# A change to a kernel

A Trainium2 kernel in raw Bass. Each change is traced through the code before it is run; then its result is given, and at the end why.

## The inputs

The reference program's inputs, by name, type and shape:

~~~text
x: float32 [16, 112, 256]
ctx_1024: float32 [16, 375, 256]
mask_1x1xSxS2_if1: int32 [1, 1, 112, 375]
mask_BxS2_bf1: bool [16, 375]
L0_attn_Wqkv: float32 [256, 768]
L0_attn_bqkv: float32 [768]
L0_attn_Wproj: float32 [256, 256]
L0_attn_bproj: float32 [256]
L0_attn_gamma: float32 []
L0_xattn_W_q: float32 [256, 256]
L0_xattn_W_k: float32 [256, 256]
L0_xattn_W_v: float32 [256, 256]
L0_xattn_W_o: float32 [256, 256]
L0_ffn_gate_w: float32 [256, 8]
L0_ffn_gate_b: float32 [8]
L0_ffn_w1: float32 [8, 256, 1024]
L0_ffn_b1: float32 [8, 1024]
L0_ffn_w2: float32 [8, 1024, 256]
L0_ffn_b2: float32 [8, 256]
L0_ffn_ws1: float32 [256, 1024]
L0_ffn_bs1: float32 [1024]
L0_ffn_ws2: float32 [1024, 256]
L0_ffn_bs2: float32 [256]
L1_attn_Wq: float32 [256, 256]
L1_attn_bq: float32 [256]
L1_attn_Wk: float32 [256, 256]
L1_attn_bk: float32 [256]
L1_attn_Wv: float32 [256, 256]
L1_attn_bv: float32 [256]
L1_attn_Wo: float32 [256, 256]
L1_attn_bo: float32 [256]
L1_attn_J_attn: float32 [16, 16, 16]
L1_attn_lambda_attn: float32 []
L1_xattn_W_q: float32 [256, 256]
L1_xattn_b_q: float32 [256]
L1_xattn_W_kv: float32 [256, 512]
L1_xattn_b_kv: float32 [512]
L1_xattn_W_o: float32 [256, 256]
L1_xattn_b_o: float32 [256]
L1_ffn_q_w: float32 [1024, 256]
L1_ffn_k_w: float32 [1024, 256]
L1_ffn_v_w: float32 [64, 256, 128]
L1_ffn_o_w: float32 [64, 128, 256]
L1_ffn_sel_v_w: float32 [64, 256]
L1_ffn_sel_o_w: float32 [64, 256]
L1_ffn_route_scale: float32 [1]
~~~

## The kernel

This version passes the check below. Parts that the changes do not touch are left out, as marked.

~~~python
from contextlib import ExitStack
import concourse.bass as bass
from concourse import mybir
F32 = mybir.dt.float32
F32R = mybir.dt.float32r
U8 = mybir.dt.uint8
I32 = mybir.dt.int32
ALU = mybir.AluOpType
ACT = mybir.ActivationFunctionType
AX = mybir.AxisListType
B, T, D = 16, 112, 256
TOK = B * T
P = 128
DC = D // P
S2 = 375
KT, KP = 3, 125
CB = 4
NC = B // CB
CT = CB * T
H, HD = 16, 16
EPS = 1e-5
NEG = 4.0e9
ds = bass.ds
# ... lines 24 to 34 left out
    def sb(self, name, shape, dt=F32):
        return self.stack.enter_context(self.nc.sbuf_tensor(f"{self.name}_{name}", shape, dt))
# ... lines 37 to 40 left out
    def sem(self, name):
        self.sems.append(self.nc.alloc_semaphore(f"{self.name}_{name}"))
        return self.sems[-1]
    def block(self):
        return self.stack.enter_context(self.nc.Block())
class Chain:
    def __init__(self, engine, sem, base=0):
        self.engine, self.sem, self.base, self.n = engine, sem, base, 0
    def link(self, instruction, passed=None):
        self.n += 1
        instruction.then_inc(self.sem, 1)
        if passed is None:
            self.engine.wait_ge(self.sem, self.base + self.n)
        else:
            wait_apart(self.engine, passed, (self.sem, self.base + self.n))
def wait(engine, sem, count):
    if not isinstance(count, int) or count > 0:
        engine.wait_ge(sem, count)
def wait_apart(engine, passed, *waits):
    for sem, count in waits:
        wait(engine, sem, count)
    if not all(isinstance(count, int) for sem, count in waits):
# ... lines 63 to 67 left out
def rows(ap, n):
    return ap.rearrange("(a n) -> a n", a=1).broadcast_to([n, ap.shape[0]])
def column(ap, m):
    return ap[m * P:(m + 1) * P].rearrange("(p a) -> p a", a=1)
def stage_load(nc, x_in, x, xt, ident):
    with Stage(nc, "load") as s:
        ps = s.banks("ps", 4)
        loaded, ident_zero, ident_ready = s.sem("loaded"), s.sem("ident_zero"), s.sem("ident_ready")
        transposed, xt_ready = s.sem("transposed"), s.sem("xt_ready")
        block = s.block()
        @block.sync
        def _(sp):
            sp.dma_start(x[:], x_in.rearrange("b t d -> t b d")).then_inc(loaded, 16)
        @block.gpsimd
        def _(pool):
            pool.memset(ident[:], 0.0).then_inc(ident_zero, 1)
            pool.wait_ge(ident_zero, 1)
            pool.affine_select(out=ident[:], in_=ident[:], compare_op=ALU.not_equal, fill=1.0, base=0,
                               pattern=[[-1, P]], channel_multiplier=1).then_inc(ident_ready, 1)
        @block.tensor
        def _(pe):
            pe.wait_ge(loaded, 16)
            pe.wait_ge(ident_ready, 1)
            for c in range(NC):
                for d in range(DC):
                    n = c * DC + d
                    if n >= 4:
                        pe.wait_ge(xt_ready, n - 3)
                    for j in range(CB):
                        last = nc.tensor.transpose(ps[:, n % 4, j * T:(j + 1) * T],
                                                   x[:, c * CB + j, d * P:(d + 1) * P], ident[0:T, 0:T])
                    last.then_inc(transposed, 1)
        @block.scalar
        def _(act):
            for n in range(NC * DC):
                c, d = n // DC, n % DC
                act.wait_ge(transposed, n + 1)
                nc.scalar.copy(xt[:, d, c * CT:(c + 1) * CT], ps[:, n % 4, 0:CT]).then_inc(xt_ready, 1)
def stage_decay_attention(nc, x, xt, ident, Wqkv, bqkv, Wproj, bproj, gamma):
    with Stage(nc, "decay") as s:
# ... lines 108 to 133 left out
        ps = s.banks("ps", 8)
# ... lines 135 to 137 left out
        xs_ready, qk_done, v_done, qk_ready = (s.sem(n) for n in ("xs_ready", "qk_done", "v_done", "qk_ready"))
        chain = s.sem("chain")
        s_done, shifted, exped, normed = s.sem("s_done"), s.sem("shifted"), s.sem("exped"), s.sem("normed")
# ... lines 141 to 143 left out
        block = s.block()
        CHAIN = 12
        @block.sync
        def _(sp):
            sp.dma_start(w[:], Wqkv.rearrange("(c p) n -> p c n", p=P)).then_inc(w_loaded, 16)
            sp.dma_start(wp[:], Wproj.rearrange("(c p) n -> p c n", p=P)).then_inc(w_loaded, 16)
            for m in range(4):
                sp.dma_start(qk_bias[:, m:m + 1], column(bqkv, m)).then_inc(w_loaded, 16)
            sp.dma_start(v_bias[:], rows(bqkv[2 * D:3 * D], T)).then_inc(w_loaded, 16)
            sp.dma_start(y_bias[:], rows(bproj, T)).then_inc(w_loaded, 16)
            sp.dma_start(gam[:], rows(gamma, T)).then_inc(gam_loaded, 16)
        @block.gpsimd
        def _(pool):
            c = Chain(pool, pool_chain)
            pool.memset(half[:], -0.5).then_inc(half_ready, 1)
            c.link(pool.iota(power[:], pattern=[[-1, T]], base=0, channel_multiplier=1,
                             allow_small_or_imprecise_dtypes=True))
# ... lines 161 to 163 left out
            pool.affine_select(out=mask[:], in_=mask[:], compare_op=ALU.is_ge, fill=0.0, base=0,
                               pattern=[[-1, T]], channel_multiplier=1).then_inc(mask_ready, 1)
# ... lines 166 to 274 left out
def stage_cross_attention(nc, name, x, xt, ident, ctx, weights, transposed, biases, mask, mask_by_batch):
    with Stage(nc, name) as s:
# ... lines 277 to 313 left out
        ps = s.banks("ps", 8)
# ... lines 315 to 324 left out
        s_done, s_max, exped, t_done = (s.sem(n) for n in ("s_done", "s_max", "exped", "t_done"))
# ... lines 326 to 328 left out
        xn_ready, xt_done, xt_ready, chain = (s.sem(n) for n in ("xn_ready", "xt_done", "xt_ready", "chain"))
# ... lines 330 to 333 left out
        block = s.block()
# ... lines 335 to 445 left out
        def _(pe):
# ... lines 447 to 498 left out
            def values(b, parity, h):
                wait_turned_read(pe, b, h)
                if h == 0:
                    wait(pe, o_read, b)
                r = h % 4 * 32
                for t in range(KT):
                    last = nc.tensor.matmul(ps[r:r + 32, OUT, h // 4 * T:(h // 4 + 1) * T], vv[parity][:, t, h, :],
                                            pt[:, h % NB, t * T:(t + 1) * T], start=t == 0, stop=t == KT - 1)
                last.then_inc(pv_done, 1)
# ... lines 508 to 557 left out
        def _(act):
# ... lines 559 to 580 left out
            def exponent(b, parity, h):
                act.wait_ge(s_max, b * H + h + 1)
                wait(act, t_done, b * H + h - NB + 1)
                nc.scalar.activation(pr[:, h % NB, :], sc[:, h % NB, :], ACT.Exp, bias=mn[parity][:, h:h + 1],
                                     scale=-1.0, accum_out=rs[parity][:, h:h + 1]).then_inc(exped, 1)
# ... lines 586 to 589 left out
            def tail(b, part):
# ... lines 591 to 597 left out
                else:
                    act.wait_ge(xt_done, b + 1)
                    nc.scalar.copy(xt[:, :, ds(b * T, T)], ps[:, TAIL, 0:DC * T].rearrange("p (a b) -> p a b", a=DC))\
                        .then_inc(xt_ready, 1)
            TAIL_AT = {5: 0, 9: 1, 15: 2}
            FRONT_AT = {0: 0, 1: 1, 4: 2, 5: 3, 7: 4}
            def batch(b, parity, first, last):
# ... lines 605 to 616 stand in the diff
                        tail(b - 1, TAIL_AT[i])
            for u in range(ACT_UNITS):
                front(0, 0, u)
# ... lines 620 to 626 left out
        def _(dve):
            pre = Chain(dve, chain)
# ... lines 629 to 661 left out
            def maximum(b, parity, h):
                wait_apart(dve, dve_passed, (s_done, b * H + h + 1), (exped, b * H + h - NB + 1))
                mask_of = masked[parity if mask_by_batch else 0]
                nc.vector.tensor_tensor_reduce(out=sc[:, h % NB, :], in0=ps[0:T, SCORES + h % 2, 0:S2], in1=mask_of[:],
                                               scale=-0.25, scalar=3e38, op0=ALU.add, op1=ALU.min,
# ... lines 667 to 716 left out
def stage_coupled_attention(nc, x, xt, ident, weights, biases, J, lam):
    with Stage(nc, "coupled") as s:
# ... lines 719 to 721 left out
        HP = P // HD
# ... lines 723 to 756 left out
        ps = s.banks("ps", 8)
# ... lines 758 to 761 left out
        xs_ready, qk_done, v_done, j_done = (s.sem(n) for n in ("xs_ready", "qk_done", "v_done", "j_done"))
        qk_ready, tanh_ready, v_ready, qj_ready, k_ready = (s.sem(n) for n in ("qk_ready", "tanh_ready", "v_ready", "qj_ready", "k_ready"))
        s_done, shifted, exped, summed, t_done, pt_ready, pv_done = (
            s.sem(n) for n in ("s_done", "shifted", "exped", "summed", "t_done", "pt_ready", "pv_done"))
        o_read, t1_done, otok_ready, t2_done = (s.sem(n) for n in ("o_read", "t1_done", "otok_ready", "t2_done"))
        o_ready, y_done, var_ready, rstd_ready = (s.sem(n) for n in ("o_ready", "y_done", "var_ready", "rstd_ready"))
        xn_ready, xt_done, xt_ready, chain = (s.sem(n) for n in ("xn_ready", "xt_done", "xt_ready", "chain"))
        CHAIN = G + 5
        LOADS = 11 + H
        block = s.block()
# ... lines 772 to 792 left out
        def _(pool):
# ... lines 794 to 800 left out
            c.link(pool.affine_select(out=head_mask[:], in_=head_mask[:], compare_op=ALU.is_ge, fill=0.0, base=0,
                                      pattern=[[-HD, HP]], channel_multiplier=1))
            pool.affine_select(out=head_mask[:], in_=head_mask[:], compare_op=ALU.is_ge, fill=0.0, base=HD - 1,
                               pattern=[[HD, HP]], channel_multiplier=-1).then_inc(const_ready, 1)
# ... lines 805 to 815 left out
        def _(pe):
# ... lines 817 to 864 left out
            def values(b, parity, g):
                pe.wait_ge(pt_ready, b * G + g + 1)
                if g == 0:
                    wait(pe, o_read, b)
                    pe.wait_ge(v_ready, b + 1)
                for j in range(GH):
                    last = nc.tensor.matmul(ps[j * 32:j * 32 + 32, OUT, g * T:(g + 1) * T], vv[parity][:, g * GH + j, :],
                                            pt[:, g % NB, j, :], start=True, stop=True)
                last.then_inc(pv_done, 1)
# ... lines 874 to 898 left out
            def steps(b, parity, first, last):
# ... lines 900 to 923 left out
        def _(act):
# ... lines 925 to 928 left out
            def front(b, parity, u):
# ... lines 930 to 946 left out
                else:
                    act.wait_ge(j_done, b + 1)
                    nc.scalar.activation(qj[parity][:].rearrange("p a b -> p (a b)"), bank0[:, 0:DC * T], ACT.Identity,
                                         scale=lam4[:]).then_inc(qj_ready, 1)
            bank0 = ps[:, FRONT, :]
            def exponent(b, g):
                act.wait_ge(shifted, b * G + g + 1)
                wait(act, t_done, b * G + g - NB + 1)
                wait(act, summed, b * G + g - NB + 1)
                nc.scalar.activation(pr[:, g % NB], sc[:, g % NB], ACT.Exp, scale=0.25).then_inc(exped, 1)
# ... lines 957 to 996 left out
        def _(dve):
# ... lines 998 to 1022 left out
            def tail(b, parity, part, ch):
                if part == 0:
                    dve.wait_ge(summed, b * G + G)
                    ch.link(nc.vector.reciprocal(ri[:], rs[parity][:]))
                    dve.wait_ge(t1_done, b + 1)
                    nc.vector.tensor_tensor(otok[:], ps[0:T, TAIL, :].rearrange("p (h e) -> p h e", e=32)[:, :, 0:HD],
                                            ri[:].unsqueeze(2).broadcast_to([T, H, HD]), ALU.mult).then_inc(otok_ready, 1)
# ... lines 1030 to 1036 left out
                else:
                    dve.wait_ge(rstd_ready, b + 1)
                    wait(dve, x_stored, b)
                    nc.vector.tensor_scalar(xn[:], y[:], mv[:, 0:1], rstd[:], ALU.subtract, ALU.mult).then_inc(xn_ready, 1)
# ... lines 1041 to 1060 left out
            ch = Chain(dve, chain, B * CHAIN - 5)
            for part in range(3):
                tail(B - 1, 1, part, ch)
def split_tokens(nc, s, act, dve, xt, xh, xl, high_ready, low_ready):
    for c in range(NC):
        cols = slice(c * CT, (c + 1) * CT)
        if act is not None:
            nc.scalar.copy(xh[:, :, cols], xt[:, :, cols]).then_inc(high_ready, 1)
        if dve is not None:
            dve.wait_ge(high_ready, c + 1)
            nc.vector.tensor_sub(xl[:, :, cols], xt[:, :, cols], xh[:, :, cols].bitcast(F32)).then_inc(low_ready, 1)
def top_two(nc, chain, ramp, values, best, second, sel1, sel2, work, groups, E):
    def wide(v):
# ... lines 1074 to 1086 stand in the diff
        gb = s.sb("gb", [T, E])
        b2_all = s.sb("b2_all", [E + 1, D])
        ramp = s.sb("ramp", [T, E])
        logits = s.sb("logits", [T, B, E])
        best, second, work, share, rest = (s.sb(n, [T, B]) for n in ("best", "second", "work", "share", "rest"))
        sel1, sel2 = (s.sb(n, [T, B, E]) for n in ("sel1", "sel2"))
        comb = s.sb("comb", [T, B, E + 1])
        ps = s.banks("ps", 8)
        loaded, ramp_ready, logits_done, chain_sem = (s.sem(n) for n in ("loaded", "ramp_ready", "logits_done", "chain"))
        gap_ready, exped, comb_ready, turned, comb_t_ready, bias_done, acc_ready = (
            s.sem(n) for n in ("gap_ready", "exped", "comb_ready", "turned", "comb_t_ready", "bias_done", "acc_ready"))
        block = s.block()
        @block.sync
        def _(sp):
            sp.dma_start(gw[:], gate_w.rearrange("(c p) e -> p c e", p=P)).then_inc(loaded, 16)
            sp.dma_start(gb[:], rows(gate_b, T)).then_inc(loaded, 16)
            sp.dma_start(b2_all[0:E, :], b2).then_inc(loaded, 16)
            sp.dma_start(b2_all[E:E + 1, :], bs2.rearrange("(a n) -> a n", a=1)).then_inc(loaded, 16)
        @block.gpsimd
        def _(pool):
            pool.iota(ramp[:], pattern=[[-1, E]], base=E, channel_multiplier=0,
                      allow_small_or_imprecise_dtypes=True)
            pool.memset(comb[:], 1.0).then_inc(ramp_ready, 1)
        @block.tensor
        def _(pe):
            pe.wait_ge(loaded, 64)
# ... lines 1113 to 1116 left out
            last.then_inc(logits_done, 1)
# ... lines 1118 to 1131 left out
        def _(act):
            act.wait_ge(gap_ready, 1)
            nc.scalar.activation(share[:], work[:], ACT.Exp).then_inc(exped, 1)
            for c in range(NC):
                act.wait_ge(turned, c + 1)
                nc.scalar.copy(comb_t[:, c * CT:(c + 1) * CT], ps[0:E + 1, 1 + c, 0:CT]).then_inc(comb_t_ready, 1)
        @block.vector
        def _(dve):
            c = Chain(dve, chain_sem)
            dve.wait_ge(ramp_ready, 1)
            dve.wait_ge(loaded, 64)
# ... lines 1143 to 1149 stand in the diff
            c.link(nc.vector.reciprocal(rest[:], rest[:]))
            c.link(nc.vector.tensor_mul(share[:], share[:], rest[:]))
            c.link(nc.vector.tensor_tensor(sel1[:], sel1[:], rest[:].unsqueeze(2).broadcast_to([T, B, E]), ALU.mult))
            c.link(nc.vector.tensor_tensor(sel2[:], sel2[:], share[:].unsqueeze(2).broadcast_to([T, B, E]), ALU.mult))
            nc.vector.tensor_add(comb[:, :, 0:E], sel1[:], sel2[:]).then_inc(comb_ready, 1)
            for n in range(NC * DC):
                dve.wait_ge(bias_done, n + 1)
                cols = slice(n // DC * CT, (n // DC + 1) * CT)
                nc.vector.tensor_add(acc[:, n % DC, cols], ps[:, 5 + n % 2, 0:CT], xt[:, n % DC, cols]).then_inc(acc_ready, 1)
def stage_moe(nc, x, xt, ident, w1, b1, w2, ws1, bs1, ws2, comb_t, acc, E, HID):
    HT = HID // P
    with Stage(nc, "moe") as s:
        xh, xl = (s.sb(n, [P, DC, TOK], F32R) for n in ("xh", "xl"))
# ... lines 1163 to 1171 left out
        gate = s.sb("gate", [P, 2, CT])
# ... lines 1173 to 1175 left out
        ps = s.banks("ps", 8)
# ... lines 1177 to 1179 left out
        x_high, x_low, up_done, gelu_done, chain, h_ready, down_done = (
            s.sem(n) for n in ("x_high", "x_low", "up_done", "gelu_done", "chain", "h_ready", "down_done"))
# ... lines 1182 to 1184 left out
        block = s.block()
# ... lines 1186 to 1198 left out
        def _(sp):
            sp.dma_start(w1_raw[:], ws1.rearrange("(c p) n -> p c n", p=P)).then_inc(w_loaded, 16)
            sp.dma_start(w2_raw[:], ws2.rearrange("(m p) n -> p m n", p=P)).then_inc(w_loaded, 16)
            sp.dma_start(b1_rows[0:E * HT, :], b1.rearrange("e (m p) -> (e m) p", p=P)).then_inc(b_loaded, 16)
            sp.dma_start(b1_rows[E * HT:(E + 1) * HT, :], bs1.rearrange("(m p) -> m p", p=P)).then_inc(b_loaded, 16)
            with sp.Fori(0, E) as e:
                sp.wait_ge(w_low, e * PIECES + PIECES)
                sp.dma_start(w1_raw[:].unsqueeze(1), w1[ds(e, 1)].rearrange("a (c p) n -> p a c n", p=P)).then_inc(w_loaded, 16)
                sp.dma_start(w2_raw[:].unsqueeze(1), w2[ds(e, 1)].rearrange("a (m p) n -> p a m n", p=P)).then_inc(w_loaded, 16)
        @block.gpsimd
        def _(pool):
            pool.memset(ones[:], 1.0).then_inc(ones_ready, 1)
# ... lines 1211 to 1326 left out
def stage_moe_norm(nc, x, xt, ident, acc):
    with Stage(nc, "moenorm") as s:
# ... lines 1329 to 1333 left out
        ps = s.banks("ps", 8)
        turned, chain, half_ready, var_ready, rstd_ready, x_ready, xt_done, xt_ready = (
            s.sem(n) for n in ("turned", "chain", "half_ready", "var_ready", "rstd_ready", "x_ready", "xt_done", "xt_ready"))
        block = s.block()
# ... lines 1338 to 1340 left out
        def _(pool):
            pool.memset(half[:], -0.5).then_inc(half_ready, 1)
            pool.wait_ge(half_ready, 1)
            for c in range(NC):
                pool.wait_ge(var_ready, c + 1)
                pool.tensor_tensor(rstd[:, c * CB:(c + 1) * CB], var[:, c * CB:(c + 1) * CB],
                                   half[:, c * CB:(c + 1) * CB], ALU.pow).then_inc(rstd_ready, 1)
# ... lines 1348 to 1362 left out
        def _(act):
            for c in range(NC):
                for k in range(DC):
                    act.wait_ge(xt_done, c * DC + k + 1)
                    nc.scalar.copy(xt[:, k, c * CT:(c + 1) * CT], ps[:, 2 * c + k, 0:CT]).then_inc(xt_ready, 1)
        @block.vector
        def _(dve):
# ... lines 1370 to 1382 left out
            def scale(c):
                dve.wait_ge(rstd_ready, c + 1)
                for b in range(c * CB, c * CB + CB):
                    last = nc.vector.tensor_scalar(x[:, b, :], token_major(b), mv[:, b, 0:1], rstd[:, b:b + 1],
                                                   ALU.subtract, ALU.mult)
                last.then_inc(x_ready, 1)
            for c in range(NC):
                statistics(c)
# ... lines 1391 to 1422 stand in the diff
            pe.wait_ge(sel_ready, 1)
            for b in range(B):
                for k in range(DC):
                    last = nc.tensor.matmul(ps[0:T, b // CB, b % CB * P:(b % CB + 1) * P], xt[:, k, b * T:(b + 1) * T],
                                            sel[:, k, :], start=k == 0, stop=k == DC - 1)
                if b % CB == CB - 1:
                    last.then_inc(logits_done, 1)
        @block.scalar
# ... lines 1431 to 1463 stand in the diff
        vw = [[s.sb(f"vw{b}{i}", [P, DC, E * PW], F32R) for i in range(2)] for b in range(2)]
        ow = [[s.sb(f"ow{b}{i}", [P, E, D], F32R) for i in range(2)] for b in range(2)]
        qkw = [s.sb(f"qkw{i}", [P, DC, 2 * P], F32R) for i in range(2)]
        qk = s.sb("qk", [P, 2, TOK])
# ... lines 1468 to 1474 stand in the diff
        pr = s.sb("pr", [T, CB, T])
        pt = s.sb("pt", [T, CB, T])
        rs = s.sb("rs", [T, CB])
# ... lines 1478 to 1489 stand in the diff
            head(0, 0, True, False)
            with engine.Fori(0, (HS - 2) // 2) as i:
                head(i * 2 + 1, 1, False, False)
                head(i * 2 + 2, 0, False, False)
            head(HS - 1, 1, False, True)
            drain()
        def chunk_of(h, b):
            c, step = b // CB - 1, b % CB
            return h * NC + c, c % NC, step
        def v_pieces(parity):
            return [(v_raw[:, k].rearrange("p e d -> p (e d)"), vw[parity][0][:, k, :], vw[parity][1][:, k, :])
                    for k in range(DC)]
# ... lines 1502 to 1507 stand in the diff
            def load_v(h):
                for k in range(DC):
                    sp.dma_start(v_raw[:, k], v_w[ds(h * E, E), k * P:(k + 1) * P, :].rearrange("e p d -> p e d"))\
                        .then_inc(v_loaded, 16)
            def load_qk(h):
                sp.dma_start(qk_raw[:, 0, :], q_w[ds(h * PW, PW)]).then_inc(qk_loaded, 16)
# ... lines 1514 to 1519 stand in the diff
            with sp.Fori(1, HS) as h:
                sp.wait_ge(vw_low, h * DC)
                load_v(h)
                sp.wait_ge(qkw_turned, h)
# ... lines 1524 to 1532 stand in the diff
                for k in range(DC):
                    for n in range(2):
                        last = nc.tensor.transpose(ps[:, QUERIES, k * 2 * P + n * P:k * 2 * P + (n + 1) * P],
                                                   qk_raw[:, n, k * P:(k + 1) * P], ident[:])
                last.then_inc(qkw_turned, 1)
            def queries(h, c):
                pe.wait_ge(qkw_low, h + 1)
                for n in range(2):
                    wait(pe, qk_ready, (h * NC + c) * 2 + n - 1)
                    for k in range(DC):
                        last = split_product(nc, ps[:, QUERIES + n, 0:CT], [a[:, k, n * P:(n + 1) * P] for a in qkw],
                                             [a[:, k, c * CT:(c + 1) * CT] for a in (xh, xl)], k == 0, k == DC - 1)
                    last.then_inc(qk_done, 1)
            def values(h, parity, b):
                slot = h * B + b
                if b == 0:
                    pe.wait_ge(vw_low, h * DC + DC)
                for n in range(2):
                    wait(pe, (v_dve, v_act)[n], slot)
                    for k in range(DC):
                        last = split_product(nc, ps[0:T, VALUES + n, :], [a[:, k, b * T:(b + 1) * T] for a in (xh, xl)],
                                             [a[:, k, n * EH * PW:(n + 1) * EH * PW] for a in vw[parity]],
                                             k == 0, k == DC - 1)
                    last.then_inc(values_done, 1)
            def outputs(h, parity, b):
# ... lines 1558 to 1560 left out
                if b == 0:
                    pe.wait_ge(ow_low, h * 2 + 2)
# ... lines 1563 to 1567 left out
            def attend(chunk, c, step):
                if step == 0:
                    pe.wait_ge(qk_ready, chunk * 2 + 2)
                    wait(pe, shifted, chunk)
# ... lines 1572 to 1575 left out
                    last.then_inc(s_done, 1)
                elif step == 1:
                    pe.wait_ge(exped, chunk + 1)
                    wait(pe, ct_low, chunk)
# ... lines 1580 to 1582 left out
                elif step == 2:
                    pe.wait_ge(pt_ready, chunk + 1)
                    pe.wait_ge(v_ready, (chunk + 1) * CB)
# ... lines 1586 to 1589 left out
            def head(h, parity, first, last):
                for b in range(B):
                    if not first or b >= CB:
                        attend(*chunk_of(h, b))
# ... lines 1594 to 1597 left out
                    values(h, parity, b)
                    if not first:
                        outputs(h - 1, 1 - parity, b)
            def drain():
                for b in range(B):
                    if b < CB:
                        attend(*chunk_of(HS, b))
                    outputs(HS - 1, 1, b)
            turn_weights(0)
# ... lines 1607 to 1613 stand in the diff
            def weights_turned(h):
                act.wait_ge(qkw_turned, h + 1)
                nc.scalar.copy(qkw[0][:].rearrange("p a b -> p (a b)"), ps[:, QUERIES, :]).then_inc(qkw_high, 1)
            def queries(h, c):
# ... lines 1618 to 1632 stand in the diff
                    act.wait_ge(shifted, chunk + 1)
                    wait(act, t_done, chunk)
                    wait(act, summed, chunk)
                    nc.scalar.activation(pr[:], sc[:], ACT.Exp, scale=SCALE).then_inc(exped, 1)
                elif step == 1:
                    act.wait_ge(t_done, chunk + 1)
                    wait(act, c_done, chunk)
                    nc.scalar.copy(pt[:].rearrange("p a b -> p (a b)"), ps[0:T, TURNED, 0:CT]).then_inc(pt_ready, 1)
                elif step == 2:
                    act.wait_ge(c_done, chunk + 1)
                    nc.scalar.copy(cth[:, c * CT:(c + 1) * CT], ps[:, TURNED, 0:CT]).then_inc(ct_high, 1)
            def head(h, parity, first, last):
                for b in range(B):
                    if not first or b >= CB:
                        attend(*chunk_of(h, b))
                    if b == QK_AT and not last:
# ... lines 1649 to 1655 stand in the diff
                        raw, high, low = v_pieces(1 - parity)[V_AT[b]]
                        nc.scalar.copy(high, raw).then_inc(vw_high, 1)
                    if b in O_AT:
                        if O_AT[b] == 0:
                            act.wait_ge(o_loaded, h * 16 + 16)
                        raw, high, low = o_pieces(parity)[O_AT[b]]
                        nc.scalar.copy(high, raw).then_inc(ow_high, 1)
            def drain():
                for b in range(CB):
                    attend(*chunk_of(HS, b))
            weights_turned(0)
# ... lines 1667 to 1673 stand in the diff
            def weights_turned(h):
# ... lines 1675 to 1685 stand in the diff
                dve.wait_ge(v_act, slot + 1)
                nc.vector.reduce_sum(v[:, b, :], vt[:, b % 2].rearrange("p e d -> p d e"), axis=AX.X).then_inc(v_ready, 1)
            def outputs(h, b, pairs):
                slot = h * B + b
                for n in pairs:
                    dve.wait_ge(out_done, slot * EH + n + 1)
                    for i in range(2):
                        e = 2 * n + i
                        dve.wait_ge(out_step, slot * E + e + 4)
# ... lines 1695 to 1701 stand in the diff
                    bank = ps[0:T, SCORES, 0:CT].rearrange("p (a b) -> p a b", a=CB)
                    nc.vector.reduce_max(mx[:], bank, axis=AX.X).then_inc(mx_ready, 1)
                    dve.wait_ge(mx_ready, chunk + 1)
                    wait(dve, exped, chunk)
                    nc.vector.tensor_tensor(sc[:], bank, mx[:].unsqueeze(2).broadcast_to([T, CB, T]), ALU.subtract)\
                        .then_inc(shifted, 1)
                elif step == 1:
                    dve.wait_ge(exped, chunk + 1)
                    nc.vector.reduce_sum(rs[:], pr[:], axis=AX.X).then_inc(summed, 1)
# ... lines 1711 to 1733 stand in the diff
                        outputs(h - 1, b, (0, 1))
                    values_sum(h, b)
                    if not first:
                        outputs(h - 1, b, (2, 3))
                    if b in V_AT and not last:
                        raw, high, low = v_pieces(1 - parity)[V_AT[b]]
                        dve.wait_ge(vw_high, h * DC + DC + V_AT[b] + 1)
                        nc.vector.tensor_sub(low, raw, high.bitcast(F32)).then_inc(vw_low, 1)
                    if b in O_AT:
                        raw, high, low = o_pieces(parity)[O_AT[b]]
                        dve.wait_ge(ow_high, h * 2 + O_AT[b] + 1)
                        nc.vector.tensor_sub(low, raw, high.bitcast(F32)).then_inc(ow_low, 1)
# ... lines 1746 to 1752 stand in the diff
            dve.sem_inc(out_step, 4)
            weights_turned(0)
            over_heads(dve, head, drain)
def stage_final_norm(nc, x, out):
    with Stage(nc, "final") as s:
# ... lines 1758 to 1762 left out
        half_ready, chain, var_ready, rstd_ready, y_ready, stored = (
            s.sem(n) for n in ("half_ready", "chain", "var_ready", "rstd_ready", "y_ready", "stored"))
        block = s.block()
        @block.gpsimd
        def _(pool):
            pool.memset(half[:], -0.5).then_inc(half_ready, 1)
            pool.wait_ge(half_ready, 1)
            for c in range(NC):
                part = slice(c * CB, (c + 1) * CB)
                pool.wait_ge(var_ready, c + 1)
                pool.tensor_tensor(rstd[:, part], var[:, part], half[:, part], ALU.pow).then_inc(rstd_ready, 1)
# ... lines 1774 to 1792 left out
        def _(sp):
            for c in range(NC):
                part = slice(c * CB, (c + 1) * CB)
                sp.wait_ge(y_ready, c + 1)
                sp.dma_start(out[part].rearrange("b t d -> t b d"), x[:, part, :]).then_inc(stored, 16)
            sp.wait_ge(stored, 16 * NC)
# ... lines 1799 to 1801 left out
        block = s.block()
        @block.sync
        def _(sp):
            sp.dma_start(out.rearrange("b t d -> t b d"), x[:]).then_inc(stored, 16)
            sp.wait_ge(stored, 16)
def build(nc, i, out, stages=(1, 2, 3, 4, 5, 6)):
    with Stage(nc, "all") as s:
        x = s.sb("x", [T, B, D])
        xt = s.sb("xt", [P, DC, TOK])
        ident = s.sb("ident", [P, P])
# ... lines 1812 to 1819 left out
        if 3 in stages:
            E, _, HID = i["L0_ffn_w1"].shape
            with Stage(nc, "experts") as f:
                comb_t = f.sb("comb_t", [E + 1, TOK])
                acc = f.sb("acc", [P, DC, TOK])
                stage_moe_routes(nc, x, xt, ident, i["L0_ffn_gate_w"], i["L0_ffn_gate_b"], i["L0_ffn_b2"],
                                 i["L0_ffn_bs2"], comb_t, acc, E)
                stage_moe(nc, x, xt, ident, i["L0_ffn_w1"], i["L0_ffn_b1"], i["L0_ffn_w2"], i["L0_ffn_ws1"],
                          i["L0_ffn_bs1"], i["L0_ffn_ws2"], comb_t, acc, E, HID)
                stage_moe_norm(nc, x, xt, ident, acc)
        if 4 in stages:
            stage_coupled_attention(nc, x, xt, ident, [i["L1_attn_W" + n] for n in "qkvo"],
                                    [i["L1_attn_b" + n] for n in "qkvo"], i["L1_attn_J_attn"],
                                    i["L1_attn_lambda_attn"])
        if 5 in stages:
            kv, kvb = i["L1_xattn_W_kv"], i["L1_xattn_b_kv"]
            stage_cross_attention(nc, "cross1", x, xt, ident, i["ctx_1024"],
                                  [i["L1_xattn_W_q"], kv[:, 0:D], kv[:, D:2 * D], i["L1_xattn_W_o"]], [False] * 4,
                                  [i["L1_xattn_b_q"], kvb[0:D], kvb[D:2 * D], i["L1_xattn_b_o"]],
                                  i["mask_BxS2_bf1"], True)
        if 6 in stages:
            HE, _, PW = i["L1_ffn_v_w"].shape
# ... lines 1842 to 1852 stand in the diff
_INS = [
    "x", "ctx_1024", "mask_1x1xSxS2_if1", "mask_BxS2_bf1", "L0_attn_Wqkv", "L0_attn_bqkv", "L0_attn_Wproj",
    "L0_attn_bproj", "L0_attn_gamma", "L0_xattn_W_q", "L0_xattn_W_k", "L0_xattn_W_v", "L0_xattn_W_o",
# ... lines 1856 to 1858 left out
    "L1_xattn_W_kv", "L1_xattn_b_kv", "L1_xattn_W_o", "L1_xattn_b_o", "L1_ffn_q_w", "L1_ffn_k_w", "L1_ffn_v_w",
    "L1_ffn_o_w", "L1_ffn_sel_v_w", "L1_ffn_sel_o_w", "L1_ffn_route_scale",
]
def kernel(**inputs):
    import numpy as _np
    import concourse.bacc as _bacc
    from concourse import mybir as _mybir
    from concourse.bass_utils import run_bass_kernel_spmd as _run
# ... lines 1867 to 1877 left out
~~~

## The check

Each version is built for the chip and then run in the instruction-level simulator with its race detector on. The run must end, and the outputs must be finite and agree with the reference within bounds. A version can fail by a data race, a semaphore race, a deadlock, NaN or inf, wrong values, a read of memory that it has not written, or a refusal by the build. The simulator fills memory that was never written with NaN and refuses most reads of bytes that still belong to an earlier tile.

## Change 1, to the kernel above

~~~diff
--- before.py
+++ after.py
@@ -605,12 +605,12 @@
                 for i in range(H):
                     if not first and TAIL_AT.get(i) == 0:
                         tail(b - 1, 0)
-                    exponent(b, parity, i)
                     if (i - EL) % 2 == 1:
                         if i >= EL:
                             evacuate(b, i - EL)
                         elif not first:
                             evacuate(b - 1, i - EL + H)
+                    exponent(b, parity, i)
                     if not last and i in FRONT_AT:
                         front(b + 1, 1 - parity, FRONT_AT[i])
                     if not first and TAIL_AT.get(i, 0) > 0:
@@ -1074,13 +1074,19 @@
         return v[:].unsqueeze(2).broadcast_to([T, groups, E])
     for n, (top, sel) in enumerate(((best, sel1), (second, sel2))):
         chain.link(nc.vector.reduce_max(top[:], values[:], axis=AX.X))
+        yield
         chain.link(nc.vector.tensor_tensor(sel[:], values[:], wide(top), ALU.is_equal))
+        yield
         chain.link(nc.vector.tensor_tensor(sel[:], sel[:], ramp[:].unsqueeze(1).broadcast_to([T, groups, E]), ALU.mult))
+        yield
         chain.link(nc.vector.reduce_max(work[:], sel[:], axis=AX.X))
+        yield
         chain.link(nc.vector.tensor_tensor(sel[:], sel[:], wide(work), ALU.is_equal))
+        yield
         if n == 0:
             chain.link(nc.vector.scalar_tensor_tensor(out=values[:], in0=sel[:], scalar=-3e38, in1=values[:],
                                                       op0=ALU.mult, op1=ALU.add))
+            yield
 def stage_moe_routes(nc, x, xt, ident, gate_w, gate_b, b2, bs2, comb_t, acc, E):
     with Stage(nc, "routes") as s:
         gw = s.sb("gw", [P, DC, E])
@@ -1143,7 +1149,8 @@
             dve.wait_ge(logits_done, 1)
             c.link(nc.vector.tensor_tensor(logits[:], ps[0:T, 0, 0:B * E].rearrange("p (b e) -> p b e", e=E),
                                            gb[:].unsqueeze(1).broadcast_to([T, B, E]), ALU.add))
-            top_two(nc, c, ramp, logits, best, second, sel1, sel2, work, B, E)
+            for _ in top_two(nc, c, ramp, logits, best, second, sel1, sel2, work, B, E):
+                pass
             nc.vector.tensor_sub(work[:], second[:], best[:]).then_inc(gap_ready, 1)
             dve.wait_ge(exped, 1)
             c.link(nc.vector.tensor_scalar_add(rest[:], share[:], 1.0))
@@ -1391,32 +1398,21 @@
                 if c:
                     scale(c - 1)
             scale(NC - 1)
-def stage_switch_routes(nc, xt, ident, sel_v_w, sel_o_w, route_scale, gates, groups, E):
-    GR = B * groups
-    with Stage(nc, "switchroutes") as s:
+def stage_switch_logits(nc, xt, xh, xl, ident, sel_v_w, sel_o_w, ex):
+    with Stage(nc, "switchlogits") as s:
         sel_rows = s.sb("sel_rows", [P, D])
         sel = s.sb("sel", [P, DC, P])
-        scale = s.sb("scale", [T, 1])
-        ramp = s.sb("ramp", [T, E])
-        ex = s.sb("ex", [T, GR, E])
-        best, second, work = (s.sb(n, [T, GR]) for n in ("best", "second", "work"))
-        sel1, sel2 = (s.sb(n, [T, GR, E]) for n in ("sel1", "sel2"))
         ps = s.banks("ps", 5)
-        loaded, ramp_ready, sel_turned, sel_ready, logits_done, exped, chain = (
-            s.sem(n) for n in ("loaded", "ramp_ready", "sel_turned", "sel_ready", "logits_done", "exped", "chain"))
+        loaded, sel_turned, sel_ready, logits_done, x_high, x_low = (
+            s.sem(n) for n in ("loaded", "sel_turned", "sel_ready", "logits_done", "x_high", "x_low"))
         block = s.block()
         @block.sync
         def _(sp):
             sp.dma_start(sel_rows[0:P // 2, :], sel_v_w).then_inc(loaded, 16)
             sp.dma_start(sel_rows[P // 2:P, :], sel_o_w).then_inc(loaded, 16)
-            sp.dma_start(scale[:], rows(route_scale, T)).then_inc(loaded, 16)
-        @block.gpsimd
-        def _(pool):
-            pool.iota(ramp[:], pattern=[[-1, E]], base=E, channel_multiplier=0,
-                      allow_small_or_imprecise_dtypes=True).then_inc(ramp_ready, 1)
         @block.tensor
         def _(pe):
-            pe.wait_ge(loaded, 48)
+            pe.wait_ge(loaded, 32)
             for k in range(DC):
                 last = nc.tensor.transpose(ps[:, 4, k * P:(k + 1) * P], sel_rows[:, k * P:(k + 1) * P], ident[:])
             last.then_inc(sel_turned, 1)
@@ -1431,33 +1427,47 @@
         def _(act):
             act.wait_ge(sel_turned, 1)
             nc.scalar.copy(sel[:].rearrange("p a b -> p (a b)"), ps[:, 4, 0:D]).then_inc(sel_ready, 1)
-            n = GR // NC
+            split_tokens(nc, s, act, None, xt, xh, xl, x_high, x_low)
             for c in range(NC):
                 act.wait_ge(logits_done, c + 1)
-                nc.scalar.activation(ex[:, c * n:(c + 1) * n, :].rearrange("p a b -> p (a b)"), ps[0:T, c, :], ACT.Exp,
-                                     scale=-1.0).then_inc(exped, 1)
+                nc.scalar.activation(ex[:, c * CB:(c + 1) * CB, :].rearrange("p a b -> p (a b)"), ps[0:T, c, :], ACT.Exp,
+                                     scale=-1.0)
         @block.vector
         def _(dve):
-            c = Chain(dve, chain)
-            dve.wait_ge(ramp_ready, 1)
-            dve.wait_ge(loaded, 48)
-            dve.wait_ge(exped, NC)
-            c.link(nc.vector.tensor_scalar_add(ex[:], ex[:], 1.0))
-            c.link(nc.vector.reciprocal(ex[:], ex[:]))
-            top_two(nc, c, ramp, ex, best, second, sel1, sel2, work, GR, E)
-            c.link(nc.vector.tensor_add(work[:], best[:], second[:]))
-            c.link(nc.vector.tensor_scalar_max(work[:], work[:], 1e-9))
-            c.link(nc.vector.reciprocal(work[:], work[:]))
-            c.link(nc.vector.tensor_scalar(work[:], work[:], scale[:], None, ALU.mult))
-            for sel_n, value in ((sel1, best), (sel2, second)):
-                c.link(nc.vector.tensor_mul(value[:], value[:], work[:]))
-                c.link(nc.vector.tensor_tensor(sel_n[:], sel_n[:], value[:].unsqueeze(2).broadcast_to([T, GR, E]), ALU.mult))
-            c.link(nc.vector.tensor_add(gates[:].rearrange("p b (g e) -> p (b g) e", e=E), sel1[:], sel2[:]))
-def stage_switch(nc, x, xt, ident, q_w, k_w, v_w, o_w, gates, HS, E, PW):
+            split_tokens(nc, s, None, dve, xt, xh, xl, x_high, x_low)
+LINKS = 23
+def choose_gates(nc, chain, ramp, scale, ex, h, gate, best, second, work, sel1, sel2, chosen, E):
+    groups = 2 * B
+    chain.link(nc.vector.tensor_scalar_add(gate[:].rearrange("p (b o) e -> p b o e", o=2),
+                                           ex[:].rearrange("p b (o g) -> p b o g", o=2)[:, :, :, ds(h * E, E)], 1.0))
+    yield
+    chain.link(nc.vector.reciprocal(gate[:], gate[:]))
+    yield
+    yield from top_two(nc, chain, ramp, gate, best, second, sel1, sel2, work, groups, E)
+    chain.link(nc.vector.tensor_add(work[:], best[:], second[:]))
+    yield
+    chain.link(nc.vector.tensor_scalar_max(work[:], work[:], 1e-9))
+    yield
+    chain.link(nc.vector.reciprocal(work[:], work[:]))
+    yield
+    chain.link(nc.vector.tensor_scalar(work[:], work[:], scale[:], None, ALU.mult))
+    yield
+    for sel, value in ((sel1, best), (sel2, second)):
+        chain.link(nc.vector.tensor_mul(value[:], value[:], work[:]))
+        yield
+        chain.link(nc.vector.tensor_tensor(sel[:], sel[:], value[:].unsqueeze(2).broadcast_to([T, groups, E]), ALU.mult))
+        yield
+    chain.link(nc.vector.tensor_add(chosen[:].rearrange("p b o e -> p (b o) e"), sel1[:], sel2[:]))
+    yield
+def stage_switch(nc, x, xh, xl, ident, q_w, k_w, v_w, o_w, route_scale, ex, HS, E, PW):
     SCALE = float(PW) ** -0.5
     EH = E // 2
     with Stage(nc, "switch") as s:
-        xh, xl = (s.sb(n, [P, DC, TOK], F32R) for n in ("xh", "xl"))
+        scale = s.sb("scale", [T, 1])
+        ramp = s.sb("ramp", [T, E])
+        gate, sel1, sel2 = (s.sb(n, [T, 2 * B, E]) for n in ("gate", "sel1", "sel2"))
+        best, second, work = (s.sb(n, [T, 2 * B]) for n in ("best", "second", "work"))
+        chosen = [s.sb(f"chosen{i}", [T, B, 2, E]) for i in range(2)]
         v_raw = s.sb("v_raw", [P, DC, E, PW])
         o_raw = s.sb("o_raw", [P, E, D])
         qk_raw = s.sb("qk_raw", [P, 2, D])
@@ -1468,7 +1478,6 @@
         cth, ctl = (s.sb(n, [P, TOK], F32R) for n in ("cth", "ctl"))
         v = s.sb("v", [T, B, PW])
         vt = s.sb("vt", [T, 2, E, PW])
-        gv = s.sb("gv", [T, B, E])
         go = s.sb("go", [T, B, E])
         mx = s.sb("mx", [T, CB])
         sc = s.sb("sc", [T, CB, T])
@@ -1478,12 +1487,12 @@
         ri = s.sb("ri", [T, CB])
         ps = s.banks("ps", 8)
         VALUES, OUTPUTS, QUERIES, SCORES, TURNED = 0, 2, 4, 6, 7
-        names = ("v_loaded", "o_loaded", "qk_loaded", "x_high", "x_low", "vw_high", "vw_low", "ow_high", "ow_low",
-                 "qkw_turned", "qkw_high", "qkw_low", "gv_ready", "qk_done", "qk_ready", "values_done", "v_act", "v_dve",
+        names = ("v_loaded", "o_loaded", "qk_loaded", "scale_loaded", "ramp_ready", "vw_high", "vw_low", "ow_high", "ow_low",
+                 "qkw_turned", "qkw_high", "qkw_low", "chain", "qk_done", "qk_ready", "values_done", "v_act", "v_dve",
                  "v_ready", "s_done", "mx_ready", "shifted", "exped", "summed", "ri_ready", "go_ready", "t_done",
                  "pt_ready", "c_done", "ct_high", "ct_low", "out_done", "out_step")
-        (v_loaded, o_loaded, qk_loaded, x_high, x_low, vw_high, vw_low, ow_high, ow_low, qkw_turned, qkw_high, qkw_low,
-         gv_ready, qk_done, qk_ready, values_done, v_act, v_dve, v_ready, s_done, mx_ready, shifted, exped, summed,
+        (v_loaded, o_loaded, qk_loaded, scale_loaded, ramp_ready, vw_high, vw_low, ow_high, ow_low, qkw_turned, qkw_high, qkw_low,
+         chain, qk_done, qk_ready, values_done, v_act, v_dve, v_ready, s_done, mx_ready, shifted, exped, summed,
          ri_ready, go_ready, t_done, pt_ready, c_done, ct_high, ct_low, out_done, out_step) = (s.sem(n) for n in names)
         block = s.block()
         def over_heads(engine, head, drain):
@@ -1502,6 +1511,7 @@
         def o_pieces(parity):
             return [(o_raw[:, n:n + EH, :], ow[parity][0][:, n:n + EH, :], ow[parity][1][:, n:n + EH, :])
                     for n in (0, EH)]
+        CHOOSE_AT = range(1, 13)
         V_AT, O_AT, QK_AT = {3: 0, 5: 1}, {7: 0, 9: 1}, 14
         @block.sync
         def _(sp):
@@ -1514,6 +1524,7 @@
                 sp.dma_start(qk_raw[:, 1, :], k_w[ds(h * PW, PW)]).then_inc(qk_loaded, 16)
             def load_o(h):
                 sp.dma_start(o_raw[:], o_w[ds(h * E, E)].rearrange("e p d -> p e d")).then_inc(o_loaded, 16)
+            sp.dma_start(scale[:], rows(route_scale, T)).then_inc(scale_loaded, 16)
             load_v(0)
             load_qk(0)
             load_o(0)
@@ -1524,9 +1535,12 @@
                 load_qk(h)
                 sp.wait_ge(ow_low, h * 2)
                 load_o(h)
+        @block.gpsimd
+        def _(pool):
+            pool.iota(ramp[:], pattern=[[-1, E]], base=E, channel_multiplier=0,
+                      allow_small_or_imprecise_dtypes=True).then_inc(ramp_ready, 1)
         @block.tensor
         def _(pe):
-            pe.wait_ge(x_low, NC)
             def turn_weights(h):
                 pe.wait_ge(qk_loaded, h * 32 + 32)
                 wait(pe, qk_ready, h * NC * 2)
@@ -1607,7 +1621,6 @@
             over_heads(pe, head, drain)
         @block.scalar
         def _(act):
-            split_tokens(nc, s, act, None, xt, xh, xl, x_high, x_low)
             act.wait_ge(v_loaded, DC * 16)
             for raw, high, low in v_pieces(0):
                 nc.scalar.copy(high, raw).then_inc(vw_high, 1)
@@ -1618,15 +1631,15 @@
                 for n in range(2):
                     act.wait_ge(qk_done, (h * NC + c) * 2 + n + 1)
                     nc.scalar.copy(qk[:, n, c * CT:(c + 1) * CT], ps[:, QUERIES + n, 0:CT]).then_inc(qk_ready, 1)
-            def values(h, b):
+            def values(h, parity, b):
                 slot = h * B + b
                 if b == 0:
-                    act.wait_ge(gv_ready, h + 1)
+                    act.wait_ge(chain, (h + 1) * LINKS)
                 act.wait_ge(values_done, slot * 2 + 2)
                 wait(act, v_ready, slot - 1)
                 for e in range(EH):
                     last = nc.scalar.activation(vt[:, b % 2, EH + e, :], ps[0:T, VALUES + 1, e * PW:(e + 1) * PW], ACT.Copy,
-                                                scale=gv[:, b, EH + e:EH + e + 1])
+                                                scale=chosen[parity][:, b, 0, EH + e:EH + e + 1])
                 last.then_inc(v_act, 1)
             def attend(chunk, c, step):
                 if step == 0:
@@ -1649,7 +1662,7 @@
                         weights_turned(h + 1)
                     if b % CB == 1:
                         queries(h, b // CB)
-                    values(h, b)
+                    values(h, parity, b)
                     if b in V_AT and not last:
                         if V_AT[b] == 0:
                             act.wait_ge(v_loaded, (h + 2) * DC * 16)
@@ -1667,7 +1680,13 @@
             over_heads(act, head, drain)
         @block.vector
         def _(dve):
-            split_tokens(nc, s, None, dve, xt, xh, xl, x_high, x_low)
+            def choose(h, parity):
+                return choose_gates(nc, Chain(dve, chain, h * LINKS), ramp, scale, ex, h, gate, best, second, work,
+                                    sel1, sel2, chosen[parity], E)
+            dve.wait_ge(scale_loaded, 16)
+            dve.wait_ge(ramp_ready, 1)
+            for _ in choose(0, 0):
+                pass
             for n, (raw, high, low) in enumerate(v_pieces(0)):
                 dve.wait_ge(vw_high, n + 1)
                 nc.vector.tensor_sub(low, raw, high.bitcast(F32)).then_inc(vw_low, 1)
@@ -1675,11 +1694,11 @@
                 dve.wait_ge(qkw_high, h + 1)
                 nc.vector.tensor_sub(qkw[1][:].rearrange("p a b -> p (a b)"), ps[:, QUERIES, :],
                                      qkw[0][:].bitcast(F32).rearrange("p a b -> p (a b)")).then_inc(qkw_low, 1)
-            def values(h, b):
+            def values(h, parity, b):
                 slot = h * B + b
                 dve.wait_ge(values_done, slot * 2 + 1)
                 nc.vector.tensor_tensor(vt[:, b % 2, 0:EH, :], ps[0:T, VALUES, :].rearrange("p (e d) -> p e d", e=EH),
-                                        gv[:, b, 0:EH].unsqueeze(2).broadcast_to([T, EH, PW]), ALU.mult).then_inc(v_dve, 1)
+                                        chosen[parity][:, b, 0, 0:EH].unsqueeze(2).broadcast_to([T, EH, PW]), ALU.mult).then_inc(v_dve, 1)
             def values_sum(h, b):
                 slot = h * B + b
                 dve.wait_ge(v_dve, slot + 1)
@@ -1695,7 +1714,7 @@
                         nc.vector.scalar_tensor_tensor(out=x[:, b, :], in0=ps[0:T, OUTPUTS + n % 2, i * D:(i + 1) * D],
                                                        scalar=go[:, b, e:e + 1], in1=x[:, b, :], op0=ALU.mult,
                                                        op1=ALU.add).then_inc(out_step, 1)
-            def attend(chunk, c, step, h):
+            def attend(chunk, c, step, parity):
                 if step == 0:
                     dve.wait_ge(s_done, chunk + 1)
                     wait(dve, shifted, chunk)
@@ -1711,23 +1730,28 @@
                     dve.wait_ge(summed, chunk + 1)
                     nc.vector.reciprocal(ri[:], rs[:]).then_inc(ri_ready, 1)
                     dve.wait_ge(ri_ready, chunk + 1)
-                    nc.vector.tensor_tensor(go[:, c * CB:(c + 1) * CB, :],
-                                            gates[:, c * CB:(c + 1) * CB, ds((h + HS) * E, E)],
+                    nc.vector.tensor_tensor(go[:, c * CB:(c + 1) * CB, :], chosen[parity][:, c * CB:(c + 1) * CB, 1, :],
                                             ri[:].unsqueeze(2).broadcast_to([T, CB, E]), ALU.mult).then_inc(go_ready, 1)
                 elif step == 2:
                     dve.wait_ge(ct_high, chunk + 1)
                     nc.vector.tensor_sub(ctl[:, c * CT:(c + 1) * CT], ps[:, TURNED, 0:CT],
                                          cth[:, c * CT:(c + 1) * CT].bitcast(F32)).then_inc(ct_low, 1)
             def head(h, parity, first, last):
-                wait(dve, v_act, h * B)
-                nc.vector.tensor_copy(gv[:], gates[:, :, ds(h * E, E)]).then_inc(gv_ready, 1)
-                dve.wait_ge(gv_ready, h + 1)
+                if not last:
+                    steps = choose(h + 1, 1 - parity)
                 for b in range(B):
                     if not first or b >= CB:
-                        attend(*chunk_of(h, b), h if b >= CB else h - 1)
+                        attend(*chunk_of(h, b), parity if b >= CB else 1 - parity)
                     if b == QK_AT and not last:
                         weights_turned(h + 1)
-                    values(h, b)
+                    values(h, parity, b)
+                    if not last and b in CHOOSE_AT:
+                        if b == CHOOSE_AT[-1]:
+                            wait(dve, v_act, h * B)
+                            wait(dve, v_dve, h * B)
+                            wait(dve, go_ready, h * NC)
+                        for _ in range(2):
+                            next(steps, None)
                     if not first:
                         if b % CB == 0:
                             dve.wait_ge(go_ready, (h - 1) * NC + b // CB + 1)
@@ -1746,7 +1770,7 @@
             def drain():
                 for b in range(B):
                     if b < CB:
-                        attend(*chunk_of(HS, b), HS - 1)
+                        attend(*chunk_of(HS, b), 1)
                     if b % CB == 0:
                         dve.wait_ge(go_ready, (HS - 1) * NC + b // CB + 1)
                     outputs(HS - 1, b, range(EH))
@@ -1842,11 +1866,11 @@
             HS = i["L1_ffn_q_w"].shape[0] // PW
             E = HE // HS
             with Stage(nc, "switchgates") as f:
-                gates = f.sb("gates", [T, B, 2 * HE])
-                stage_switch_routes(nc, xt, ident, i["L1_ffn_sel_v_w"], i["L1_ffn_sel_o_w"], i["L1_ffn_route_scale"],
-                                    gates, 2 * HS, E)
-                stage_switch(nc, x, xt, ident, i["L1_ffn_q_w"], i["L1_ffn_k_w"], i["L1_ffn_v_w"], i["L1_ffn_o_w"],
-                             gates, HS, E, PW)
+                ex = f.sb("ex", [T, B, 2 * HE])
+                xh, xl = (f.sb(n, [P, DC, TOK], F32R) for n in ("xh", "xl"))
+                stage_switch_logits(nc, xt, xh, xl, ident, i["L1_ffn_sel_v_w"], i["L1_ffn_sel_o_w"], ex)
+                stage_switch(nc, x, xh, xl, ident, i["L1_ffn_q_w"], i["L1_ffn_k_w"], i["L1_ffn_v_w"],
+                             i["L1_ffn_o_w"], i["L1_ffn_route_scale"], ex, HS, E, PW)
             stage_final_norm(nc, x, out)
         else:
             stage_store(nc, x, out)
~~~

### Trace

1. The hunks, in order.
 - Cross attention, ACT `batch`: `exponent(b, parity, i)` moves below the `evacuate` calls. It touches `pr`, `rs` and `exped`.
 - `top_two`: becomes a generator, with a `yield` after each `chain.link`.
 - `stage_moe_routes`: drains that generator with `for _ in top_two(...): pass`.
 - `stage_switch_routes` becomes `stage_switch_logits`: it writes `ex`, `xh`, `xl` and uses `x_high`, `x_low`; the gpsimd block and `exped` are gone, and `loaded` is waited to 32.
 - New `LINKS = 23` and `choose_gates`, using `gate`, `best`, `second`, `work`, `sel1`, `sel2`, `chosen`.
 - `stage_switch`: new buffers; `gv` removed; semaphores `x_high`, `x_low`, `gv_ready` replaced by `scale_loaded`, `ramp_ready`, `chain`; a scale DMA and an iota added.
 - PE loses `pe.wait_ge(x_low, NC)`. ACT `values` waits on `chain`. DVE `head` calls `next` twice per trip for b in 1..12; `go` reads `chosen[parity]`.
 - `build`: `ex`, `xh`, `xl` live in the outer stage.

2. Cross attention move. Does ACT now wait for something that only its own later exponent can produce? `evacuate(b, i - EL)` concerns head i-EL. The branch `elif not first: evacuate(b - 1, i - EL + H)` is useful only for EL >= 1, and then head i-EL had its exponent on an earlier trip. The values of EL and NB and the body of `evacuate` are left out. The printed lines show no cycle here; this stays a small unknown.

3. `top_two` and routes. Each `yield` follows its link, so draining emits the same instructions in the same order, on the same `Chain` object `c`. In routes `c` has base 0 and keeps its count in `self.n`, so the sequence is as before. This closes.

4. `stage_switch_logits`. `loaded` gets 16 from each of two DMAs, 32 in all, and PE waits for 32. ACT splits tokens, and DVE waits `high_ready` c+1 before each low half. ACT writes `ex` with no increment; the reader is in the next stage's block. How a block or `Stage` ends is left out, but `gates` also crossed from one stage to the next with no semaphore shown at the reader. The PE wait on `x_low` went because `xl` is now written one stage earlier, and it rests on that same boundary.

5. Shapes and space. `qk_raw` takes `q_w[ds(h*PW, PW)]` on 128 partitions, so PW = 128. A VALUES bank of 512 holds EH*PW, so EH = 4 and E = 8. The selector rows fill P = 2*HE, so HE = 64 and HS = 8.
 Outer bytes per partition: x 16384, xt 14336, ident 512, ex 8192, xh and xl 28672; together 68096.
 Large stage buffers: v_raw 8192, o_raw 8192, qk_raw 2048, vw 32768, ow 32768, qkw 4096, qk 14336, cth and ctl 14336, v 8192, vt 8192; together 133120.
 Small ones: scale 4, ramp 32, gate/sel1/sel2 3072, best/second/work 384, chosen 2048, go 512, mx/rs/ri 48, sc/pr/pt 5376; together 11476.
 The total is 212692. The Trainium skill (SBUF) gives about 208 KiB usable, about 212,800, so about 100 bytes remain. Padding four small tensors to 32 bytes would add 76. It fits, narrowly; the "about" leaves some risk.

6. Operands of `choose_gates`. The first link reads `ex` as [T, 16, 2, 8] and writes `gate` in the same shape, on SBUF, with three free dims. `scale[:]` is a [T, 1] fp32 pointer scalar; DVE waits `scale_loaded` 16 and `ramp_ready` 1 before the first use. All are legal on the Vector engine.

7. Is 23 the number of links per head? Count:
 - `tensor_scalar_add`, `reciprocal`: 2.
 - `top_two`: five links for n = 0 (reduce_max, is_equal, mult, reduce_max, is_equal) plus the `scalar_tensor_tensor` under `if n == 0`, giving 6; five for n = 1; total 11. Running total 13.
 - `tensor_add`, `tensor_scalar_max`, `reciprocal`, `tensor_scalar`: 4, running total 17.
 - The loop over `((sel1, best), (sel2, second))`: 2 links each, 4, running total 21.
 - The final `tensor_add` into `chosen`: 22.
 Each link does `instruction.then_inc(self.sem, 1)`, exactly one increment. The count is 22, while `LINKS = 23`.

8. Could another instruction supply the 23rd increment? `chain` takes the slot that `gv_ready` had in the tuple, and the old increment by `tensor_copy(gv[:], ...)` is deleted. The left-out lines of `stage_switch` are unchanged and the old stage had no name `chain`, so they cannot increment it. The only increments come from `choose`.

9. First trips by hand. Before `over_heads`, DVE drains `choose(0, 0)`: base 0, waits 1 to 22, all met. `chain` stands at 22.
 In head 0, b = 0, ACT runs `queries(0, CB...)` only when b % CB == 1, so it reaches `values(0, 0, 0)` at once. There `act.wait_ge(chain, (h + 1) * LINKS)` asks for 23. ACT stops with `chain` at 22.
 DVE in head 0, b = 0: `steps = choose(1, 1)` makes a generator and emits nothing. `first` is true, so no `attend`. `values(0, 0, 0)` waits `values_done` 1, which PE can supply. `b in CHOOSE_AT` is false, as the range starts at 1. Then `values_sum(0, 0)` runs `dve.wait_ge(v_act, slot + 1)`, that is `v_act` >= 1.
 `v_act` is incremented only by ACT after its `chain` wait. The next `chain` increment is DVE's first link of `choose(1, 1)` at b = 1, after this wait. ACT waits for DVE and DVE for ACT.

10. Would it resolve if b = 0 passed? No: the first link of `choose(1, 1)` has base 23 and raises `chain` to 23, then `wait_ge(24)` holds DVE on its own next instruction. The second stop is independent of the first.

11. The reuse waits. `next` is called twice per trip for b = 1..12, 24 calls. Link 22, the write of `chosen[1 - parity]`, falls at b = 11, while the waits on `v_act`, `v_dve` and `go_ready` stand at b = 12. With 22 links the write precedes its guard; ACT's reads of that buffer as scale belong to the previous head, and at b = 11 DVE has already waited later `v_act` counts in `values_sum`. This comes only after head 0, which is never finished.

12. Weighing. The stop in step 9 holds on every schedule, at the first batch of head 0 in the last feature stage. Ahead of it stand a possible space refusal with about 100 bytes to spare, the hidden `evacuate` and the hidden stage end. A data race before it is not shown by the printed lines. The forecast is that ACT and DVE wait on each other for ever, with `chain` stuck at 22 against a wait for 23.

Verdict before the run: it deadlocks (chance of passing: 3 in 100).

### Result

The version deadlocked.

~~~text
DeadlockException: Deadlock detected!
simulate(): machine quiescent with 44 timeline(s) still parked — deadlock:
  core 0 I-12099: parked on SemWait { wait: SyncWait { sync_type: semaphore, id: 108, ant_name: Some("switch_ow_low"), wait_mode: sem_ge_reg, wait_value: None, wait_reg: Some("SP_tmp_12074") }, receive_overhead_ns: 0 }
  core 0 I-12146: parked on SemWait { wait: SyncWait { sync_type: semaphore, id: 116, ant_name: Some("switch_v_act"), wait_mode: sem_ge_imm, wait_value: Some(1), wait_reg: None }, receive_overhead_ns: 29 }
~~~

## Trying a fix

Steps 7 to 9 found it: `switch_v_act` at 1 in I-12146 is PE's wait in `values` at b = 1, and DVE's first `values_sum` waits for the same count. `switch_ow_low` is SP's. Two of 44 timelines are printed. The repair tried sets `LINKS` to 22 and, with step 11 in mind, puts the guard on trip 11.

~~~diff
--- before.py
+++ after.py
@@ -1436,5 +1436,5 @@
         def _(dve):
             split_tokens(nc, s, None, dve, xt, xh, xl, x_high, x_low)
-LINKS = 23
+LINKS = 22
 def choose_gates(nc, chain, ramp, scale, ex, h, gate, best, second, work, sel1, sel2, chosen, E):
     groups = 2 * B
@@ -1512,5 +1512,5 @@
             return [(o_raw[:, n:n + EH, :], ow[parity][0][:, n:n + EH, :], ow[parity][1][:, n:n + EH, :])
                     for n in (0, EH)]
-        CHOOSE_AT = range(1, 13)
+        CHOOSE_AT = range(1, 12)
         V_AT, O_AT, QK_AT = {3: 0, 5: 1}, {7: 0, 9: 1}, 14
         @block.sync
~~~

With 22, ACT's wait is met by the last link of `choose(0, 0)`, and each later chain starts at the count the previous one left. Eleven trips of two links emit exactly 22, and the reuse waits now precede the write of `chosen`. Those waits ask only for counts of the previous head. Space is settled, since the simulation ran. A race or wrong value later in the switch stage could still be hidden. Chance of passing: 91 in 100.

The patched version passed the check.

The patched version passed in the simulator; it was not run on a chip. The patch cures the fault and gives up nothing: two links still go out on each of eleven trips. Both numbers were changed together, so the move of `CHOOSE_AT` is not proven by itself. DVE's first `values_sum` waits for `switch_v_act` at 1, and PE's `wait(pe, (v_dve, v_act)[n], slot)` asks for the same count at b = 1.

## Why change 1 failed

The rule is code arithmetic: a wait for `(h + 1) * LINKS` is met at the last link of `choose` for head `h` only if each `choose` makes exactly `LINKS` increments of `chain`. With fewer increments it is not met there, and with more it is met too early. The next `Chain` base rests on the same product. Before the change, a single `tensor_copy` per head incremented `gv_ready`, and ACT waited for h + 1, so there was no number of links to match.

A chip would hang too: the Trainium skill's page on debugging hangs lists unsatisfiable semaphore waits as a cause. Not run there.

The trace in hindsight. Step 7 decided it and holds; step 9 then predicted the stop, though the printed wait is PE's instead of DVE's.

Step 11 was incomplete: it answered only ACT's reads of `chosen`. DVE's own read into `go` at b = 1 is followed by chain links that DVE waits for, so it too is complete before link 22 at b = 11; `wait(dve, go_ready, h * NC)` stood at b = 12. On `go_ready`, DVE had by b = 11 waited only for `(h - 1) * NC + 3`. The patched version has the guard at b = 11, before that write; the late guard with the right count was not run.

Steps 2 and 4 rested on left-out lines, `evacuate` and the stage end. The patched version leaves both alone and passed, which settles them for the simulator; step 5's space total fitted.

To carry over. When a wait uses a constant as the number of increments per round, count every link of the generator, conditional ones included. Then check that the guard for a buffer's rewrite comes before the write, on the same trip or an earlier one.
